# A change to a kernel

A Trainium2 kernel in raw Bass. Each change is traced through the code before it is run; then its result is given, and at the end why.

## The inputs

From the reference program:

~~~python
kernel_name = 'mk_adj_preln_d2_adj_r2_82af00'
~~~

The reference program's inputs, by name, type and shape:

~~~text
x: float32 [4096, 64]
adj: int32 [4096, 4096]
L0_gnn_W: float32 [64, 64]
L0_gnn_a: float32 [128, 1]
L1_gnn_Qw: float32 [64, 512]
L1_gnn_Qb: float32 [512]
L1_gnn_Kw: float32 [64, 512]
L1_gnn_Kb: float32 [512]
L1_gnn_Vw: float32 [64, 512]
L1_gnn_Vb: float32 [512]
L1_gnn_a: float32 [8, 1024, 8]
L1_gnn_Pw: float32 [512, 64]
L1_gnn_Pb: float32 [64]
~~~

## The kernel

This version passes the check below. Parts that the changes do not touch are left out, as marked.

~~~python
from contextlib import ExitStack
import concourse.bass as bass
from concourse import mybir
def two_layer_graph_attention(nc, x, adj, W0, a0, Qw, Qb, Kw, Kb, Vw, Vb, a1, Pw, Pb, out):
    f32 = mybir.dt.float32
    bf16 = mybir.dt.bfloat16
    i8 = mybir.dt.int8
    i32 = mybir.dt.int32
    ALU = mybir.AluOpType
    ACT = mybir.ActivationFunctionType
    AX = mybir.AxisListType
    N, F = x.shape
    P = 128
    NT = N // P
    CH = 512
    NI = N // CH
    IB = CH // P
    KC, _, H = a1.shape
    HD = H * F
    CL = KC + 1
    KH = CL * H
    KHV = KC * H
    DC = HD // P
    NQ = H // 4
    G8 = 8
    NG = NT // G8
    SLOPE = 0.2
    EPS = 1e-5
    ABSENT = 1e30
    x_v = x.rearrange("(t p) f -> p t f", p=P)
    out_v = out.rearrange("(t p) f -> p t f", p=P)
    adj_v = adj.rearrange("(m p) j -> m p j", p=P)
    code_dram = nc.dram_tensor("code_scratch", (NI * P, NT * CH), i8).ap()
    x1_dram = nc.dram_tensor("x1_scratch", (NI * P, IB * F), f32).ap()
    shift_dram = nc.dram_tensor("shift_scratch", (NI * P, IB * KH), f32).ap()
    r_dram = nc.dram_tensor("r_scratch", (KH, N), f32).ap()
    ctx = ExitStack()
    with ctx:
        def sem(name):
            return ctx.enter_context(nc.semaphore(name))
        def sb(scope, name, shape, dt):
            return scope.enter_context(nc.sbuf_tensor(name, shape, dt))
        identF = sb(ctx, "identF", [P, P], f32)
# ... lines 44 to 56 left out
        identB = sb(wsc, "identB", [P, P], bf16)
        onesB = sb(wsc, "onesB", [P, 1], bf16)
        stat = sb(wsc, "stat", [P, 5, NT], f32)
        flagcol = sb(wsc, "flagcol", [P, 4], f32)
        xs = sb(wsc, "xs", [P, NT, F], f32)
        h0 = sb(wsc, "h0", [P, NT, F], f32)
        l0 = ExitStack()
        raw = sb(l0, "raw", [P, IB, N], i32)
        abf = sb(l0, "abf", [P, 2, N], bf16)
        code0 = sb(l0, "code0", [P, NT, CH], i8)
        pos0 = sb(l0, "pos0", [P, NT, CH], i8)
        r0 = sb(l0, "r0", [P, N], f32)
        share0 = sb(l0, "share0", [P, N], f32)
        sq0 = share0[:, 0:NT * F].rearrange("p (t f) -> p t f", f=F)
        h0T = share0[0:F, :]
        T0 = share0[:, 0:4 * CH].rearrange("p (s i) -> p s i", i=CH)
        wh = sb(l0, "wh", [P, NT, F + 2], f32)
        w0s = sb(l0, "w0s", [F, F + 2], f32)
        w0T = sb(l0, "w0T", [F, F], f32)
        a0s = sb(l0, "a0s", [F, 2], f32)
        wrep = sb(l0, "wrep", [F, P], f32)
        W0e = sb(l0, "W0e", [P, NT, F + 1], f32)
        th0 = sb(l0, "th0", [P, NT], f32)
        d0 = sb(l0, "d0", [P, NT], f32)
        dm = sb(l0, "dm", [P, 4], f32)
        whsum = sb(l0, "whsum", [P, F], f32)
        whmean = sb(l0, "whmean", [P, F], f32)
        A0s = sb(l0, "A0s", [F + 1, CH], f32)
        fin0 = sb(l0, "fin0", [P, 4, IB, F], f32)
        den0 = sb(l0, "den0", [P, 4, IB], f32)
        l0.close()
# ... lines 88 to 94 left out
        LL = sb(pre, "LL", [P, NT, KH], f32)
# ... lines 96 to 110 left out
        R = sb(l1, "R", [P, 2, H, CH], f32)
        T = sb(l1, "T", [P, 2, H, CH], f32)
# ... lines 113 to 117 left out
        M = sb(l1, "M", [P, 2, CH], bf16)
        accS = sb(l1, "accS", [P, 6, CH], f32)
        accT = sb(l1, "accT", [P, IB, H, F], f32)
        O = sb(l1, "O", [P, IB, H, F], f32)
# ... lines 122 to 131 left out
        ps = ctx.enter_context(nc.psum_tensor("ps", [P, 8, CH], f32))
# ... lines 133 to 139 left out
        dmax_in, dmax_out, dshift, dexp = sem("dmax_in"), sem("dmax_out"), sem("dshift"), sem("dexp")
        rrow_ps, rrow_z, rrow_done = sem("rrow_ps"), sem("rrow_z"), sem("rrow_done")
        w0_ready, mean_in, mean_ps, mean_sb = sem("w0_ready"), sem("mean_in"), sem("mean_ps"), sem("mean_sb")
        raw_ld = [sem(f"raw_ld{b}") for b in range(IB)]
        cast_done, blk_done, tg_done, ev_done = sem("cast_done"), sem("blk_done"), sem("tg_done"), sem("ev_done")
        pos_done, code_st = sem("pos_done"), sem("code_st")
        t0_made, t0_used = sem("t0_made"), sem("t0_used")
        a0_sb, a0_tr, a0_fin = sem("a0_sb"), sem("a0_tr"), sem("a0_fin")
        flag_ps, flag_sum, flag_tot, flag_done = sem("flag_ps"), sem("flag_sum"), sem("flag_tot"), sem("flag_done")
# ... lines 149 to 167 left out
            def __init__(self, eng, s):
                self.eng, self.s, self.n = eng, s, 0
            def __call__(self, ins):
                self.n += 1
                ins.then_inc(self.s, 1)
                self.eng.wait_ge(self.s, self.n)
        def held(eng, s, value):
            eng.wait_ge(s, value)
            eng.sem_inc(passed, 1)
        def layernorm(dve, link, src, cen, sq, which):
            s, mean, v, rr, t = (stat[:, n, :] for n in range(5))
            def wide(a):
                return a.unsqueeze(2).to_broadcast([P, NT, F])
# ... lines 181 to 199 left out
            def body(I, peeled):
                for e in range(u):
                    for c in range(n):
                        s = e * n + c
                        step(I * (u * n) + s, I * (u * n // 2) + s // 2, I * u + e, c, peeled and s == 0,
                             s % 2, peeled and s < 2)
# ... lines 206 to 209 left out
        def both_paths(eng, engine_type, program):
            eng.wait_ge(flag_done, 1)
            flag = eng.value_load(flagi[0:1, 0:1], min_val=0, max_val=1)
            with eng.If(flag < 1):
                program([0, 1])
            with eng.Else():
                program(list(range(KC)) + [-1])
        block = ctx.enter_context(nc.Block())
        @block.sync
        def _(sp):
            sp.dma_start(xs[:, :, :], x_v).then_inc(ld_x, 16)
            sp.dma_start(w0s[:, 0:F], W0).then_inc(ld_w0, 16)
            for half in range(2):
                sp.dma_start(a0s[:, half:half + 1], a0[half * F:(half + 1) * F, :]).then_inc(ld_w0, 16)
            with sp.Fori(0, NI) as ic:
                for b in range(IB):
                    sp.wait_ge(cast_done, ic * IB + b + 1)
                    sp.dma_start(raw[:, b, :], adj_v[bass.ds(ic * IB + b, 1), :, :].rearrange("a p j -> p (a j)"))\
                        .then_inc(raw_ld[b], 16)
            sp.wait_ge(ln_done, 2)
            sp.dma_start(x1_dram.rearrange("(c p) f -> p c f", p=P),
                         xs[:, :, :].rearrange("p (c b) f -> p c (b f)", b=IB)).then_inc(x1_st, 16)
            sp.wait_ge(rT_done, NI)
            sp.dma_start(r_dram, rT[:, :]).then_inc(rT_st, 16)
            sp.wait_ge(shift_ok, 1)
            sp.dma_start(shift_dram.rearrange("(c p) f -> p c f", p=P),
                         LL[:, :, :].rearrange("p (c b) k -> p c (b k)", b=IB)).then_inc(shift_st, 16)
            sp.wait_ge(x1_st, 16)
            sp.wait_ge(rT_st, 16)
            sp.wait_ge(shift_st, 16)
            sp.wait_ge(code_st, 16 * NI)
            sp.sem_inc(pre_end, 1)
            sp.wait_ge(pre_end, 5)
            def program(kvals):
                n = len(kvals)
                def step(S, half, ic, c, first, par, early):
                    if not early:
                        sp.wait_ge(t_made, (S - 1) * (NT * NQ))
                    k = c
                    sp.dma_start(R[:, par, :, :],
                                 r_dram[k * H:(k + 1) * H, bass.ds(ic * CH, CH)].partition_broadcast(P))\
                        .then_inc(r_ld[par], 16)
                    if c == 0:
                        for hf in range(2):
                            if not first:
                                held(sp, mask_made, S * NT - (1 - hf) * (NT // 2))
                            w = NT // 2
                            sp.dma_start(code[:, hf * w:(hf + 1) * w, :],
                                         code_dram[bass.ds(ic * P, P), hf * w * CH:(hf + 1) * w * CH]
                                         .rearrange("p (t i) -> p t i", t=w)).then_inc(code_ld[hf], 16)
                class_steps(sp, kvals, step, lambda S, ic: None)
            both_paths(sp, "SP", program)
        @block.gpsimd
        def _(pool):
# ... lines 264 to 270 left out
            nc.gpsimd.memset(zerosB[:, :], 0.0).then_inc(consts, 1)
            nc.gpsimd.memset(onesB[:, :], 1.0).then_inc(consts, 1)
            nc.gpsimd.memset(onesF[:, :], 1.0).then_inc(consts, 1)
            for c in range(CL):
                nc.gpsimd.memset(classneg[:, c:c + 1], float(-c if c < KC else 1)).then_inc(consts, 1)
            pool.wait_ge(dmax_in, 1)
            nc.gpsimd.partition_all_reduce(dm[:, 1:2], dm[:, 0:1], P, bass.bass_isa.ReduceOp.max)\
                .then_inc(dmax_out, 1)
            with pool.Fori(0, NI) as ic:
                held(pool, ev_done, (ic + 1) * (IB * NG))
                pool.dma_start(code_dram[bass.ds(ic * P, P), :], code0[:, :, :].rearrange("p t i -> p (t i)"))\
                    .then_inc(code_st, 16)
            pool.wait_ge(flag_sum, 1)
            nc.gpsimd.partition_all_reduce(flagcol[:, 3:4], flagcol[:, 2:3], P, bass.bass_isa.ReduceOp.max)\
                .then_inc(flag_tot, 1)
            pool.wait_ge(pre_end, 5)
            pbase = link.n
            def program(kvals):
                n = len(kvals)
                def stage(S, c, q, u, early=False):
                    jt = q * 2 + u
                    if not early:
                        held(pool, pe_quad, (S * NT + jt - 1) * NQ)
                    dj = dd[:, bass.ds(jt, 1), c * H:(c + 1) * H].rearrange("p a h -> p (a h)")
                    nc.gpsimd.tensor_tensor(Ws[:, u, :, :],
                                            vp[:, bass.ds(jt, 1), :].rearrange("p a (h f) -> p (a h) f", h=H),
                                            dj.unsqueeze(2).to_broadcast([P, H, F]), ALU.mult).then_inc(w_staged, 1)
                    nc.gpsimd.tensor_copy(Ds[:, u, :, :], dj.unsqueeze(2).to_broadcast([P, H, 32]))\
                        .then_inc(w_staged, 1)
                PER = 3 * 2 * IB
                CSTEPS = 20
                def scales(S, ic, c):
                    held(pool, accT_done, S * 6)
                    held(pool, shift_ld, (ic + 1) * 16)
                    L = shift[:, :, c * H:(c + 1) * H]
# ... lines 306 to 308 left out
                    def wide(a):
                        return a.rearrange("p (b h) -> p b h", h=H)
# ... lines 311 to 343 left out
                def merge(S, c, piece, count):
                    A = accT[:, :, :, :].rearrange("p b (q h) f -> p (b q) h f", q=NQ)[:, bass.ds(piece, 1), :, :]\
# ... lines 346 to 348 left out
                    def factor(w):
                        return ab[:, w, :].rearrange("p (a h) -> p a h", h=4)[:, bass.ds(piece, 1), :]\
                            .rearrange("p a h -> p (a h)").unsqueeze(2).to_broadcast([P, 4, F])
# ... lines 352 to 362 left out
                FST = 6
                def finish(ic, ib, count):
                    rb = rden[:, :].rearrange("p (b h) -> p b h", h=H)[:, bass.ds(ib, 1), :]\
                        .rearrange("p a h -> p (a h)").unsqueeze(2).to_broadcast([P, H, F])
                    Ob = O[:, bass.ds(ib, 1), :, :].rearrange("p a h f -> p (a h) f")
                    rs = res[:, bass.ds(ib, 1), :].rearrange("p a f -> p (a f)")
                    xb = x1c[:, bass.ds(ib, 1), :].rearrange("p a f -> p (a f)")
                    t = tmp
                    seq = [lambda: nc.gpsimd.tensor_tensor(t[:, :, :], Ob, rb, ALU.mult),
                           lambda: nc.gpsimd.tensor_tensor(t[:, 0:4, :], t[:, 0:4, :], t[:, 4:8, :], ALU.add),
                           lambda: nc.gpsimd.tensor_tensor(t[:, 0:2, :], t[:, 0:2, :], t[:, 2:4, :], ALU.add),
                           lambda: nc.gpsimd.tensor_tensor(t[:, 0, :], t[:, 0, :], t[:, 1, :], ALU.add),
                           lambda: nc.gpsimd.tensor_tensor(t[:, 0, :], t[:, 0, :], pb[:, :], ALU.add),
                           lambda: nc.gpsimd.tensor_tensor(rs, t[:, 0, :], xb, ALU.add)]
                    for m, f in enumerate(seq):
                        f().then_inc(fstep, 1)
                        held(pool, fstep, count + m + 1)
                def store(ic):
                    pool.dma_start(out_v[:, bass.ds(ic * IB, IB), :], res[:, :, :]).then_inc(out_st, 16)
                def shifts(ic):
                    pool.dma_start(shift[:, :, :].rearrange("p b k -> p (b k)"), shift_dram[bass.ds(ic * P, P), :])\
                        .then_inc(shift_ld, 16)
# ... lines 385 to 415 left out
                def tail(S, ic):
                    pool.dma_start(x1c[:, :, :].rearrange("p b f -> p (b f)"), x1_dram[ic * P:(ic + 1) * P, :])\
                        .then_inc(x1_ld, 16)
                    scales(S, ic, n - 1)
                    with pool.Fori(0, 2 * IB) as q:
                        merge(S, n - 1, q, (S - 1) * PER + q * 3)
                    pool.wait_ge(rden_ok, NI)
                    pool.wait_ge(x1_ld, NI * 16)
                    with pool.Fori(0, IB) as q:
                        finish(ic, q, ic * (FST * IB) + q * FST)
                    store(ic)
                    pool.wait_ge(out_st, NI * 16)
# ... lines 428 to 430 left out
        def _(act):
            link = Chain(act, astep)
            for dst, w, bvec in ((qw, Qw, Qb), (kw, Kw, Kb), (vw, Vw, Vb)):
                act.dma_start(dst[0:F, :], w).then_inc(ld_l1, 16)
                act.dma_start(dst[F:F + 1, :], bvec.unsqueeze(0)).then_inc(ld_l1, 16)
            for k in range(KC):
                act.dma_start(av[:, :, k, :], a1[k].rearrange("(c p) h -> p c h", p=P)).then_inc(ld_l1, 16)
# ... lines 438 to 440 left out
            nc.scalar.activation(stat[:, 4, :], stat[:, 2, :], ACT.Sqrt).then_inc(ln_std, 1)
            act.wait_ge(dshift, 1)
            nc.scalar.activation(th0[:, :], d0[:, :], ACT.Exp, scale=1.0 - SLOPE).then_inc(dexp, 1)
            nc.scalar.activation(W0e[:, :, F], d0[:, :], ACT.Exp, scale=SLOPE).then_inc(dexp, 1)
            for g in range(NI):
                act.wait_ge(rrow_z, g + 1)
                nc.scalar.activation(r0[:, g * CH:(g + 1) * CH], r0[:, g * CH:(g + 1) * CH], ACT.Exp,
                                     scale=-(1.0 - SLOPE)).then_inc(rrow_done, 1)
            def cast(ic, b):
                m = ic * IB + b
                act.wait_ge(raw_ld[b], (ic + 1) * 16)
                act.wait_ge(blk_done, m + 1)
                nc.scalar.activation(abf[:, b % 2, :], raw[:, b, :], ACT.Copy).then_inc(cast_done, 1)
            def positive(ic, b):
                act.wait_ge(ev_done, (ic * IB + b + 1) * NG)
                nc.scalar.activation(pos0[:, :, b * P:(b + 1) * P], code0[:, :, b * P:(b + 1) * P], ACT.Relu)\
                    .then_inc(pos_done, 1)
            act.sem_inc(cast_done, IB)
            with act.Fori(0, NI) as ic:
                cast(ic, 0)
                cast(ic, 1)
                act.wait_ge(t0_made, ic * NT + 1)
                for b in range(IB):
                    positive(ic, b)
                    if b + 2 < IB:
                        cast(ic, b + 2)
            act.wait_ge(elu_in, 1)
            nc.scalar.activation(sq1[:, :, :], sq1[:, :, :], ACT.Exp).then_inc(elu_exp, 1)
            act.wait_ge(ln_var, 2)
            nc.scalar.activation(stat[:, 4, :], stat[:, 2, :], ACT.Sqrt).then_inc(ln_std, 1)
            for g in range(NI):
                act.wait_ge(aT_z, g + 1)
                nc.scalar.activation(rT[:, g * CH:(g + 1) * CH], rT[:, g * CH:(g + 1) * CH], ACT.Exp,
                                     scale=-(1.0 - SLOPE)).then_inc(rT_done, 1)
            act.wait_ge(tab_in, 1)
            nc.scalar.activation(th[:, :, :], bt[:, :, :], ACT.Exp, scale=1.0 - SLOPE).then_inc(tab_exp, 1)
            nc.scalar.activation(dd[:, :, :], bt[:, :, :], ACT.Exp, scale=SLOPE).then_inc(tab_exp, 1)
            act.wait_ge(x1_st, 16)
            for t in range(NT):
                act.wait_ge(vp_ps, t + 1)
                nc.scalar.activation(vp[:, t, :], ps[:, 4 + t % 4, :], ACT.Copy).then_inc(vp_sb, 1)
            act.wait_ge(vp_sb, NT)
            act.wait_ge(tab_exp, 2)
            act.sem_inc(pre_end, 1)
            act.wait_ge(pre_end, 5)
            def program(kvals):
                n = len(kvals)
                def mask(S, c, q, u, early=False):
                    jt = q * 2 + u
                    num = S * NT + jt
                    if not early:
                        act.wait_ge(mask_made, num - 1)
                        held(act, t_made, (num - 1) * NQ)
                    nc.scalar.activation(Mt[:, u, :], code[:, bass.ds(jt, 1), :].rearrange("p a i -> p (a i)"),
                                         ACT.Abs, bias=classneg[:, c:c + 1]).then_inc(abs_done, 1)
                    act.wait_ge(abs_done, num + 1)
                    nc.scalar.activation(M[:, u, :], Mt[:, u, :], ACT.Relu, bias=onesF[:, 0:1], scale=-1.0)\
                        .then_inc(mask_made, 1)
                def factors(ic, c):
                    act.wait_ge(ab_arg, ic * (n - 1) + c)
                    nc.scalar.activation(ab[:, :, :], abarg[:, :, :], ACT.Exp).then_inc(ab_done, 1)
                def transposed_sums(S, b):
                    act.wait_ge(acc_tr, S * 6 + b + 1)
                    tr = ps[:, 6 + b % 2, :].rearrange("p (b c) -> p b c", b=IB)
                    if b % 3 < 2:
                        pair = (b // 3) * 2 + b % 3
                        dst, src = accT[:, :, 2 * pair:2 * pair + 2, :], tr.rearrange("p b (h f) -> p b h f", f=F)
                    else:
                        Q = b // 3
                        dst, src = denT[:, :, Q * 4:Q * 4 + 4], tr.rearrange("p b (h r) -> p b h r", r=32)[:, :, :, 0]
                    nc.scalar.activation(dst, src, ACT.Copy).then_inc(accT_done, 1)
                def evacuate(S, begin=False):
                    act.wait_ge(pe_quad, (S + 1) * (NT * NQ))
                    for b in range(6):
                        if not begin:
                            act.wait_ge(acc_tr, (S - 1) * 6 + b + 1)
                        nc.scalar.activation(accS[:, b, :], ps[:, b, :], ACT.Copy).then_inc(acc_ev, 1)
# ... lines 518 to 543 left out
                def tail(S, ic):
                    evacuate(S - 1)
                    act.wait_ge(merged, (S - 1) * (3 * 2 * IB))
                    for b in range(6):
                        transposed_sums(S - 1, b)
                    factors(ic, n - 1)
# ... lines 550 to 552 left out
        def _(dve):
# ... lines 554 to 559 left out
            nc.vector.tensor_copy(w0s[:, F:F + 2], ps[0:F, 5, 0:2]).then_inc(wa_sb, 1)
            nc.vector.tensor_copy(wrep[:, :], ps[0:F, 5, 0:1].to_broadcast([F, P])).then_inc(wa_sb, 1)
            for g in range(NI):
                dve.wait_ge(hT_ps, g + 1)
                nc.vector.tensor_copy(h0T[:, g * CH:(g + 1) * CH], ps[0:F, g % 4, :]).then_inc(hT_sb, 1)
            for g in range(NI):
                dve.wait_ge(wh_ps, g + 1)
# ... lines 567 to 569 left out
            dve.wait_ge(wh_sb, NI)
            nc.vector.tensor_reduce(dm[:, 0:1], wh[:, :, F + 1], AX.X, ALU.max).then_inc(dmax_in, 1)
            nc.vector.tensor_reduce(whsum[:, :], wh[:, :, 0:F].rearrange("p t f -> p f t"), AX.X, ALU.add)\
                .then_inc(mean_in, 1)
            dve.wait_ge(dmax_out, 1)
            nc.vector.tensor_scalar(d0[:, :], wh[:, :, F + 1], dm[:, 1:2], None, ALU.subtract).then_inc(dshift, 1)
            for g in range(NI):
                dve.wait_ge(rrow_ps, g + 1)
                nc.vector.tensor_scalar(r0[:, g * CH:(g + 1) * CH], ps[:, g % 4, :], dm[:, 1:2], 0.0, ALU.add,
                                        ALU.max).then_inc(rrow_z, 1)
            dve.wait_ge(dexp, 2)
            nc.vector.tensor_tensor(W0e[:, :, 0:F], wh[:, :, 0:F], W0e[:, :, F:F + 1].to_broadcast([P, NT, F]),
                                    ALU.mult).then_inc(w0_ready, 1)
            dve.wait_ge(mean_ps, 1)
            nc.vector.tensor_copy(whmean[:, :], ps[:, 7, 0:F]).then_inc(mean_sb, 1)
            dve.wait_ge(rrow_done, NI)
            dve.wait_ge(mean_sb, 1)
            vbase = link.n
            FIN = 9
            dve.sem_inc(t0_made, 1)
            with dve.Fori(0, NI) as ic:
                for b in range(IB):
                    for g in range(NG):
                        m = (ic * IB + b) * NG + g
                        dve.wait_ge(tg_done, m + 1)
                        src = ps[:, g, :].bitcast(bf16).rearrange("p (t i) -> p t i", i=P)
                        nc.vector.tensor_scalar(code0[:, g * G8:(g + 1) * G8, b * P:(b + 1) * P], src, float(KC - 1),
                                                -1.0, ALU.min, ALU.max).then_inc(ev_done, 1)
                dve.wait_ge(pos_done, (ic + 1) * IB)
                for jt in range(NT):
                    if jt >= 4:
                        dve.wait_ge(t0_used, ic * NT + jt - 2)
                    else:
                        dve.wait_ge(t0_used, ic * NT + 1)
                    nc.vector.scalar_tensor_tensor(out=T0[:, jt % 4, :], in0=r0[:, bass.ds(ic * CH, CH)],
                                                   scalar=th0[:, jt:jt + 1], in1=pos0[:, jt, :], op0=ALU.max,
                                                   op1=ALU.min).then_inc(t0_made, 1)
                dve.wait_ge(t0_used, (ic + 1) * NT + 1)
                dve.wait_ge(code_st, (ic + 1) * 16)
                nc.vector.tensor_copy(A0s[:, :], ps[0:F + 1, 5, :]).then_inc(a0_sb, 1)
                dve.wait_ge(a0_tr, ic + 1)
                at = ps[:, 6, 0:IB * (F + 1)].rearrange("p (b f) -> p b f", f=F + 1)
                dn, pres, absent, rec = (den0[:, m, :] for m in range(4))
                def wide(a):
                    return a.unsqueeze(2).to_broadcast([P, IB, F])
# ... lines 615 to 626 left out
                for m, f in enumerate(seq):
                    f().then_inc(a0_fin, 1)
                    dve.wait_ge(a0_fin, ic * FIN + m + 1)
            dve.wait_ge(code_st, NI * 16)
            dve.wait_ge(flag_ps, 1)
            link(nc.vector.tensor_tensor(flagscr[:, :], ps[:, 4, 0:P], identF[:, :], ALU.mult))
            link(nc.vector.tensor_reduce(flagcol[:, 0:1], flagscr[:, :], AX.X, ALU.add))
# ... lines 634 to 637 left out
            nc.vector.tensor_copy(flagi[:, :], flagcol[:, 3:4]).then_inc(flag_done, 1)
            nc.vector.tensor_scalar(sq1[:, :, :], h0[:, :, :], 0.0, None, ALU.min).then_inc(elu_in, 1)
            link(nc.vector.scalar_tensor_tensor(out=xs[:, :, :], in0=h0[:, :, :], scalar=0.0, in1=xs[:, :, :],
                                                op0=ALU.max, op1=ALU.add))
# ... lines 642 to 690 left out
            def program(kvals):
                n = len(kvals)
                def probs(S, c, par, q, u, early=False):
                    jt = q * 2 + u
                    num = S * NT + jt
                    dve.wait_ge(mask_made, num + 1)
                    for h in range(H):
                        if h % 4 == 0 and not early:
                            dve.wait_ge(pe_quad, (num - 2) * NQ + h // 4 + 1)
                        last = nc.vector.scalar_tensor_tensor(
                            out=T[:, u, h, :], in0=R[:, par, h, :],
                            scalar=th[:, bass.ds(jt, 1), c * H + h:c * H + h + 1].rearrange("p a b -> p (a b)"),
                            in1=M[:, u, :], op0=ALU.max, op1=ALU.mult)
                        if h % 4 == 3:
                            last.then_inc(t_made, 1)
                def recip(S, ic):
                    dve.wait_ge(den_fin, ic + 1)
                    nc.vector.reciprocal(rden[:, :], den[:, :]).then_inc(rden_ok, 1)
                def step(S, half, ic, c, first, par, early):
                    dve.wait_ge(r_ld[par], (half + 1) * 16)
                    probs(S, c, par, 0, 0, first)
                    probs(S, c, par, 0, 1, first)
                    probs(S, c, par, 1, 0)
                    probs(S, c, par, 1, 1)
                    with dve.Fori(1, NT // 4) as q2:
                        for e in range(2):
                            probs(S, c, par, q2 * 2 + e, 0)
                            probs(S, c, par, q2 * 2 + e, 1)
                    if c == 0 and not first:
                        recip(S, ic - 1)
                class_steps(dve, kvals, step, lambda S, ic: recip(S, ic))
            both_paths(dve, "DVE", program)
        @block.tensor
        def _(pe):
# ... lines 725 to 729 left out
            def transposed(src, done, base):
                for g in range(NI):
                    if base + g >= 4:
                        pe.wait_ge(hT_sb, base + g - 3)
                    for b in range(IB):
                        last = nc.tensor.transpose(ps[0:F, g % 4, b * P:(b + 1) * P], src[:, g * IB + b, :],
                                                   identF[:, :])
                    last.then_inc(hT_ps, 1)
            pe.wait_ge(ln_done, 1)
            transposed(h0, ln_done, 0)
            pe.wait_ge(wa_sb, 2)
            for g in range(NI):
# ... lines 742 to 744 left out
                for b in range(IB):
                    t = g * IB + b
                    last = nc.tensor.matmul(ps[:, 4 + g % 4, b * (F + 2):(b + 1) * (F + 2)],
                                            h0T[:, t * P:(t + 1) * P], w0s[:, :], start=True, stop=True)
                last.then_inc(wh_ps, 1)
            for g in range(NI):
                if g >= 4:
# ... lines 752 to 754 left out
            pe.wait_ge(mean_in, 1)
            pe.wait_ge(wh_sb, NI)
            nc.tensor.matmul(ps[:, 7, 0:F], meanmat[:, :], whsum[:, :], start=True, stop=True).then_inc(mean_ps, 1)
            pe.wait_ge(w0_ready, 1)
            pe.wait_ge(rrow_z, NI)
            nc.tensor.matmul(ps[:, 4, 0:P + 1], zerosB[:, 0:P], zerosB[:, :], start=True, stop=False,
                             skip_group_check=True)
            pe.sem_inc(blk_done, 2)
            pe.sem_inc(t0_used, 1)
            with pe.Fori(0, NI) as ic:
                for b in range(IB):
                    pe.wait_ge(cast_done, (ic + 1) * IB + b + 1)
                    for g in range(NG):
                        if b > 0:
                            pe.wait_ge(ev_done, (ic * IB + b - 1) * NG + g + 1)
                        for e in range(G8):
                            j = (g * G8 + e) * P
                            blk = abf[:, b % 2, j:j + P]
                            dst = ps[:, g, :].bitcast(bf16)[:, e * P:(e + 1) * P]
                            last = nc.tensor.transpose(dst, blk, identB[:, :])
                            nc.tensor.matmul(ps[:, 4, 0:P], blk, blk, start=False, stop=False, skip_group_check=True)
                            summed = nc.tensor.matmul(ps[:, 4, P:P + 1], blk, onesB[:, :], start=False, stop=False,
                                                      skip_group_check=True)
                        last.then_inc(tg_done, 1)
                    summed.then_inc(blk_done, 1)
                for jt in range(NT):
                    pe.wait_ge(t0_made, ic * NT + jt + 2)
                    nc.tensor.matmul(ps[0:F + 1, 5, :], W0e[:, jt, :], T0[:, jt % 4, :], start=(jt == 0),
                                     stop=(jt == NT - 1)).then_inc(t0_used, 1)
                pe.wait_ge(a0_sb, ic + 1)
                for b in range(IB):
                    last = nc.tensor.transpose(ps[:, 6, b * (F + 1):(b + 1) * (F + 1)], A0s[:, b * P:(b + 1) * P],
                                               identF[0:F + 1, 0:F + 1])
                last.then_inc(a0_tr, 1)
            nc.tensor.matmul(ps[:, 4, 0:P + 1], zerosB[:, 0:P], zerosB[:, :], start=False, stop=True,
                             skip_group_check=True).then_inc(flag_ps, 1)
            pe.wait_ge(ld_l1, 16 * (6 + KC + 2))
            pe.wait_ge(flag_sum, 1)
            pe.wait_ge(a0_fin, NI * 9)
            for w, bank in ((qw, 4), (kw, 5)):
                for c in range(DC):
                    last = nc.tensor.transpose(ps[:, bank, c * (F + 1):(c + 1) * (F + 1)], w[:, c * P:(c + 1) * P],
                                               identF[0:F + 1, 0:F + 1])
                last.then_inc(wT_ps, 1)
            for h in range(H):
                last = nc.tensor.transpose(ps[0:F, 6 + h // 4, (h % 4) * (F + 1):(h % 4 + 1) * (F + 1)],
                                           vw[:, h * F:(h + 1) * F], identF[0:F + 1, 0:F + 1])
            last.then_inc(wT_ps, 1)
            pe.wait_ge(wT_sb, 4)
            for w, bank, half in ((qT, 4, 0), (kT, 5, 1)):
# ... lines 805 to 847 left out
            def program(kvals):
                n = len(kvals)
                def products(S, q, u, begin, end, first=False):
                    jt = q * 2 + u
                    num = S * NT + jt
                    pe.wait_ge(w_staged, (num + 1) * 2)
                    for Q in range(NQ):
                        pe.wait_ge(t_made, num * NQ + Q + 1)
                        if begin and not first:
                            pe.wait_ge(acc_ev, (S - 1) * 6 + 3 * Q + 3)
                        for hh in range(4):
                            h = 4 * Q + hh
                            p0 = F * (hh % 2)
                            nc.tensor.matmul(ps[p0:p0 + F, 3 * Q + hh // 2, :], Ws[:, u, h, :], T[:, u, h, :],
                                             start=begin, stop=end)
                        for hh in range(4):
                            h = 4 * Q + hh
                            last = nc.tensor.matmul(ps[32 * hh:32 * hh + 32, 3 * Q + 2, :], Ds[:, u, h, :], T[:, u, h, :],
                                                    start=begin, stop=end, tile_position=(0, 32 * hh))
                        last.then_inc(pe_quad, 1)
                def transposed_sums(S, b, skip=False):
                    pe.wait_ge(acc_ev, S * 6 + b + 1)
                    if not skip:
                        pe.wait_ge(accT_done, S * 6 + b - 1)
                    for i in range(IB):
                        last = nc.tensor.transpose(ps[:, 6 + b % 2, i * P:(i + 1) * P],
                                                   accS[:, b, i * P:(i + 1) * P], identF[:, :])
                    last.then_inc(acc_tr, 1)
                def step(S, half, ic, c, first, par, early):
                    for q in range(3):
                        products(S, q, 0, q == 0, False, first)
                        products(S, q, 1, False, False)
                        if not first:
                            for b in (2 * q, 2 * q + 1):
                                transposed_sums(S - 1, b, early and b < 2)
                    products(S, 3, 0, False, False)
                    products(S, 3, 1, False, False)
                    with pe.Fori(2, NT // 4 - 1) as q2:
                        for e in range(2):
                            products(S, q2 * 2 + e, 0, False, False)
                            products(S, q2 * 2 + e, 1, False, False)
                    products(S, NT // 2 - 2, 0, False, False)
                    products(S, NT // 2 - 2, 1, False, False)
                    products(S, NT // 2 - 1, 0, False, False)
                    products(S, NT // 2 - 1, 1, False, True)
                def tail(S, ic):
                    for b in range(6):
                        transposed_sums(S - 1, b)
                class_steps(pe, kvals, step, tail)
            both_paths(pe, "PE", program)
_INS = ['x', 'adj', 'L0_gnn_W', 'L0_gnn_a', 'L1_gnn_Qw', 'L1_gnn_Qb', 'L1_gnn_Kw', 'L1_gnn_Kb', 'L1_gnn_Vw',
        'L1_gnn_Vb', 'L1_gnn_a', 'L1_gnn_Pw', 'L1_gnn_Pb']
def kernel(**inputs):
# ... lines 901 to 906 left out
    for name in _INS:
        a = _np.ascontiguousarray(inputs[name])
        arrays[f"in_{name}"] = a
        args.append(nc.dram_tensor(f"in_{name}", a.shape, _mybir.dt.from_np(a.dtype), kind="ExternalInput").ap())
    shape = arrays["in_x"].shape
    out = nc.dram_tensor("out_0", shape, _mybir.dt.float32, kind="ExternalOutput").ap()
# ... lines 913 to 916 left out
~~~

## The check

Each version is built for the chip and then run in the instruction-level simulator with its race detector on. The run must end, and the outputs must be finite and agree with the reference within bounds. A version can fail by a data race, a semaphore race, a deadlock, NaN or inf, wrong values, a read of memory that it has not written, or a refusal by the build. The simulator fills memory that was never written with NaN and refuses most reads of bytes that still belong to an earlier tile.

## Change 1, to the kernel above

~~~diff
--- before.py
+++ after.py
@@ -24,6 +24,8 @@
     NQ = H // 4
     G8 = 8
     NG = NT // G8
+    GW = G8 * P
+    TS = 8
     SLOPE = 0.2
     EPS = 1e-5
     ABSENT = 1e30
@@ -61,27 +63,30 @@
         xs = sb(wsc, "xs", [P, NT, F], f32)
         h0 = sb(wsc, "h0", [P, NT, F], f32)
         l0 = ExitStack()
-        raw = sb(l0, "raw", [P, IB, N], i32)
-        abf = sb(l0, "abf", [P, 2, N], bf16)
+        raw = sb(l0, "raw", [P, NG, IB, GW], i32)
+        abf = sb(l0, "abf", [P, 2, IB, GW], bf16)
         code0 = sb(l0, "code0", [P, NT, CH], i8)
         pos0 = sb(l0, "pos0", [P, NT, CH], i8)
         r0 = sb(l0, "r0", [P, N], f32)
         share0 = sb(l0, "share0", [P, N], f32)
         sq0 = share0[:, 0:NT * F].rearrange("p (t f) -> p t f", f=F)
         h0T = share0[0:F, :]
-        T0 = share0[:, 0:4 * CH].rearrange("p (s i) -> p s i", i=CH)
+        T0 = share0[:, 0:TS * CH].rearrange("p (s i) -> p s i", i=CH)
         wh = sb(l0, "wh", [P, NT, F + 2], f32)
         w0s = sb(l0, "w0s", [F, F + 2], f32)
         w0T = sb(l0, "w0T", [F, F], f32)
         a0s = sb(l0, "a0s", [F, 2], f32)
         wrep = sb(l0, "wrep", [F, P], f32)
-        W0e = sb(l0, "W0e", [P, NT, F + 1], f32)
+        W0e = sb(l0, "W0e", [P, NT, F], f32)
+        W0d = sb(l0, "W0d", [P, NT, 32], f32)
+        pairI = sb(l0, "pairI", [P, F], f32)
+        sel = sb(l0, "sel", [P, 1], f32)
         th0 = sb(l0, "th0", [P, NT], f32)
         d0 = sb(l0, "d0", [P, NT], f32)
         dm = sb(l0, "dm", [P, 4], f32)
         whsum = sb(l0, "whsum", [P, F], f32)
         whmean = sb(l0, "whmean", [P, F], f32)
-        A0s = sb(l0, "A0s", [F + 1, CH], f32)
+        A0s = sb(l0, "A0s", [P, 2, CH], f32)
         fin0 = sb(l0, "fin0", [P, 4, IB, F], f32)
         den0 = sb(l0, "den0", [P, 4, IB], f32)
         l0.close()
@@ -140,9 +145,9 @@
         dmax_in, dmax_out, dshift, dexp = sem("dmax_in"), sem("dmax_out"), sem("dshift"), sem("dexp")
         rrow_ps, rrow_z, rrow_done = sem("rrow_ps"), sem("rrow_z"), sem("rrow_done")
         w0_ready, mean_in, mean_ps, mean_sb = sem("w0_ready"), sem("mean_in"), sem("mean_ps"), sem("mean_sb")
-        raw_ld = [sem(f"raw_ld{b}") for b in range(IB)]
+        raw_ld = [sem(f"raw_ld{g}") for g in range(NG)]
         cast_done, blk_done, tg_done, ev_done = sem("cast_done"), sem("blk_done"), sem("tg_done"), sem("ev_done")
-        pos_done, code_st = sem("pos_done"), sem("code_st")
+        pos_done, code_st = sem("pos_done"), [sem(f"code_st{g}") for g in range(NG)]
         t0_made, t0_used = sem("t0_made"), sem("t0_used")
         a0_sb, a0_tr, a0_fin = sem("a0_sb"), sem("a0_tr"), sem("a0_fin")
         flag_ps, flag_sum, flag_tot, flag_done = sem("flag_ps"), sem("flag_sum"), sem("flag_tot"), sem("flag_done")
@@ -221,11 +226,16 @@
             sp.dma_start(w0s[:, 0:F], W0).then_inc(ld_w0, 16)
             for half in range(2):
                 sp.dma_start(a0s[:, half:half + 1], a0[half * F:(half + 1) * F, :]).then_inc(ld_w0, 16)
-            with sp.Fori(0, NI) as ic:
-                for b in range(IB):
-                    sp.wait_ge(cast_done, ic * IB + b + 1)
-                    sp.dma_start(raw[:, b, :], adj_v[bass.ds(ic * IB + b, 1), :, :].rearrange("a p j -> p (a j)"))\
-                        .then_inc(raw_ld[b], 16)
+            def load(ic, g):
+                sp.dma_start(raw[:, g, :, :],
+                             adj_v[bass.ds(ic * IB, IB), :, g * GW:(g + 1) * GW].rearrange("b p j -> p b j"))\
+                    .then_inc(raw_ld[g], 16)
+            for g in range(NG):
+                load(0, g)
+            with sp.Fori(1, NI) as ic:
+                for g in range(NG):
+                    sp.wait_ge(cast_done, (ic - 1) * NG + g + 1)
+                    load(ic, g)
             sp.wait_ge(ln_done, 2)
             sp.dma_start(x1_dram.rearrange("(c p) f -> p c f", p=P),
                          xs[:, :, :].rearrange("p (c b) f -> p c (b f)", b=IB)).then_inc(x1_st, 16)
@@ -237,7 +247,8 @@
             sp.wait_ge(x1_st, 16)
             sp.wait_ge(rT_st, 16)
             sp.wait_ge(shift_st, 16)
-            sp.wait_ge(code_st, 16 * NI)
+            for g in range(NG):
+                sp.wait_ge(code_st[g], 16 * NI)
             sp.sem_inc(pre_end, 1)
             sp.wait_ge(pre_end, 5)
             def program(kvals):
@@ -277,9 +288,10 @@
             nc.gpsimd.partition_all_reduce(dm[:, 1:2], dm[:, 0:1], P, bass.bass_isa.ReduceOp.max)\
                 .then_inc(dmax_out, 1)
             with pool.Fori(0, NI) as ic:
-                held(pool, ev_done, (ic + 1) * (IB * NG))
-                pool.dma_start(code_dram[bass.ds(ic * P, P), :], code0[:, :, :].rearrange("p t i -> p (t i)"))\
-                    .then_inc(code_st, 16)
+                for g in range(NG):
+                    held(pool, ev_done, (ic * NG + g + 1) * IB)
+                    pool.dma_start(code_dram[bass.ds(ic * P, P), g * G8 * CH:(g + 1) * G8 * CH],
+                                   code0[:, g * G8:(g + 1) * G8, :].rearrange("p t i -> p (t i)")).then_inc(code_st[g], 16)
             pool.wait_ge(flag_sum, 1)
             nc.gpsimd.partition_all_reduce(flagcol[:, 3:4], flagcol[:, 2:3], P, bass.bass_isa.ReduceOp.max)\
                 .then_inc(flag_tot, 1)
@@ -441,29 +453,37 @@
             nc.scalar.activation(stat[:, 4, :], stat[:, 2, :], ACT.Sqrt).then_inc(ln_std, 1)
             act.wait_ge(dshift, 1)
             nc.scalar.activation(th0[:, :], d0[:, :], ACT.Exp, scale=1.0 - SLOPE).then_inc(dexp, 1)
-            nc.scalar.activation(W0e[:, :, F], d0[:, :], ACT.Exp, scale=SLOPE).then_inc(dexp, 1)
+            nc.scalar.activation(W0d[:, :, 0], d0[:, :], ACT.Exp, scale=SLOPE).then_inc(dexp, 1)
             for g in range(NI):
                 act.wait_ge(rrow_z, g + 1)
                 nc.scalar.activation(r0[:, g * CH:(g + 1) * CH], r0[:, g * CH:(g + 1) * CH], ACT.Exp,
                                      scale=-(1.0 - SLOPE)).then_inc(rrow_done, 1)
-            def cast(ic, b):
-                m = ic * IB + b
-                act.wait_ge(raw_ld[b], (ic + 1) * 16)
-                act.wait_ge(blk_done, m + 1)
-                nc.scalar.activation(abf[:, b % 2, :], raw[:, b, :], ACT.Copy).then_inc(cast_done, 1)
-            def positive(ic, b):
-                act.wait_ge(ev_done, (ic * IB + b + 1) * NG)
-                nc.scalar.activation(pos0[:, :, b * P:(b + 1) * P], code0[:, :, b * P:(b + 1) * P], ACT.Relu)\
+            def cast(ic, g):
+                if not isinstance(ic, int) or ic * NG + g >= 2:
+                    act.wait_ge(blk_done, ic * NG + g - 1)
+                act.wait_ge(raw_ld[g], (ic + 1) * 16)
+                nc.scalar.activation(abf[:, g % 2, :, :], raw[:, g, :, :], ACT.Copy).then_inc(cast_done, 1)
+            def positive(ic, g, begin=False):
+                if not begin:
+                    act.wait_ge(t0_made, (ic - 1) * NT + (g + 1) * G8)
+                act.wait_ge(ev_done, (ic * NG + g + 1) * IB)
+                nc.scalar.activation(pos0[:, g * G8:(g + 1) * G8, :], code0[:, g * G8:(g + 1) * G8, :], ACT.Relu)\
                     .then_inc(pos_done, 1)
-            act.sem_inc(cast_done, IB)
-            with act.Fori(0, NI) as ic:
-                cast(ic, 0)
-                cast(ic, 1)
-                act.wait_ge(t0_made, ic * NT + 1)
-                for b in range(IB):
-                    positive(ic, b)
-                    if b + 2 < IB:
-                        cast(ic, b + 2)
+            cast(0, 0)
+            for g in range(1, NG):
+                cast(0, g)
+                positive(0, g - 1, True)
+            def chunk(ic, second):
+                for g in range(NG):
+                    cast(ic, g)
+                    if g == 0:
+                        positive(ic - 1, NG - 1, second)
+                    else:
+                        positive(ic, g - 1)
+            chunk(1, True)
+            with act.Fori(2, NI) as ic:
+                chunk(ic, False)
+            positive(NI - 1, NG - 1)
             act.wait_ge(elu_in, 1)
             nc.scalar.activation(sq1[:, :, :], sq1[:, :, :], ACT.Exp).then_inc(elu_exp, 1)
             act.wait_ge(ln_var, 2)
@@ -578,35 +598,34 @@
                 nc.vector.tensor_scalar(r0[:, g * CH:(g + 1) * CH], ps[:, g % 4, :], dm[:, 1:2], 0.0, ALU.add,
                                         ALU.max).then_inc(rrow_z, 1)
             dve.wait_ge(dexp, 2)
-            nc.vector.tensor_tensor(W0e[:, :, 0:F], wh[:, :, 0:F], W0e[:, :, F:F + 1].to_broadcast([P, NT, F]),
+            nc.vector.tensor_tensor(W0e[:, :, :], wh[:, :, 0:F], W0d[:, :, 0:1].to_broadcast([P, NT, F]),
                                     ALU.mult).then_inc(w0_ready, 1)
+            nc.vector.tensor_copy(W0d[:, :, 1:32], W0d[:, :, 0:1].to_broadcast([P, NT, 31])).then_inc(w0_ready, 1)
+            nc.vector.tensor_tensor(pairI[:, :], identF[:, 0:F], identF[:, F:2 * F], ALU.add).then_inc(w0_ready, 1)
+            nc.vector.tensor_reduce(sel[:, :], identF[:, :].rearrange("p (a b) -> p a b", b=32)[:, :, 0], AX.X, ALU.add)\
+                .then_inc(w0_ready, 1)
             dve.wait_ge(mean_ps, 1)
             nc.vector.tensor_copy(whmean[:, :], ps[:, 7, 0:F]).then_inc(mean_sb, 1)
             dve.wait_ge(rrow_done, NI)
             dve.wait_ge(mean_sb, 1)
             vbase = link.n
             FIN = 9
-            dve.sem_inc(t0_made, 1)
-            with dve.Fori(0, NI) as ic:
-                for b in range(IB):
-                    for g in range(NG):
-                        m = (ic * IB + b) * NG + g
-                        dve.wait_ge(tg_done, m + 1)
-                        src = ps[:, g, :].bitcast(bf16).rearrange("p (t i) -> p t i", i=P)
-                        nc.vector.tensor_scalar(code0[:, g * G8:(g + 1) * G8, b * P:(b + 1) * P], src, float(KC - 1),
-                                                -1.0, ALU.min, ALU.max).then_inc(ev_done, 1)
-                dve.wait_ge(pos_done, (ic + 1) * IB)
-                for jt in range(NT):
-                    if jt >= 4:
-                        dve.wait_ge(t0_used, ic * NT + jt - 2)
-                    else:
-                        dve.wait_ge(t0_used, ic * NT + 1)
-                    nc.vector.scalar_tensor_tensor(out=T0[:, jt % 4, :], in0=r0[:, bass.ds(ic * CH, CH)],
-                                                   scalar=th0[:, jt:jt + 1], in1=pos0[:, jt, :], op0=ALU.max,
-                                                   op1=ALU.min).then_inc(t0_made, 1)
-                dve.wait_ge(t0_used, (ic + 1) * NT + 1)
-                dve.wait_ge(code_st, (ic + 1) * 16)
-                nc.vector.tensor_copy(A0s[:, :], ps[0:F + 1, 5, :]).then_inc(a0_sb, 1)
+            def evacuate(ic, g, b):
+                dve.wait_ge(tg_done, (ic * NG + g) * IB + b + 1)
+                src = ps[:, b, :].bitcast(bf16).rearrange("p (t i) -> p t i", i=P)
+                nc.vector.tensor_scalar(code0[:, g * G8:(g + 1) * G8, b * P:(b + 1) * P], src, float(KC - 1),
+                                        -1.0, ALU.min, ALU.max).then_inc(ev_done, 1)
+            def probs(ic, jt, begin):
+                if not begin or jt >= TS:
+                    dve.wait_ge(t0_used, ic * NT + jt - TS + 1)
+                nc.vector.scalar_tensor_tensor(out=T0[:, jt % TS, :], in0=r0[:, bass.ds(ic * CH, CH)],
+                                               scalar=th0[:, jt:jt + 1], in1=pos0[:, jt, :], op0=ALU.max,
+                                               op1=ALU.min).then_inc(t0_made, 1)
+            def sums_out(ic):
+                dve.wait_ge(t0_used, (ic + 1) * NT)
+                nc.vector.tensor_copy(A0s[:, 0, :], ps[:, 5, :]).then_inc(a0_sb, 1)
+                nc.vector.tensor_copy(A0s[:, 1, :], ps[:, 7, :]).then_inc(a0_sb, 1)
+            def finish(ic):
                 dve.wait_ge(a0_tr, ic + 1)
                 at = ps[:, 6, 0:IB * (F + 1)].rearrange("p (b f) -> p b f", f=F + 1)
                 dn, pres, absent, rec = (den0[:, m, :] for m in range(4))
@@ -627,7 +646,31 @@
                 for m, f in enumerate(seq):
                     f().then_inc(a0_fin, 1)
                     dve.wait_ge(a0_fin, ic * FIN + m + 1)
-            dve.wait_ge(code_st, NI * 16)
+            for g in range(NG):
+                for b in range(IB):
+                    evacuate(0, g, b)
+            def chunk(ic, second, edges=True):
+                for g in range(NG):
+                    dve.wait_ge(pos_done, (ic - 1) * NG + g + 1)
+                    if edges:
+                        dve.wait_ge(code_st[g], ic * 16)
+                    for b in range(IB):
+                        if edges:
+                            evacuate(ic, g, b)
+                        if g == 0 and b == 1 and not second:
+                            sums_out(ic - 2)
+                        for e in range(G8 // IB):
+                            probs(ic - 1, g * G8 + b * (G8 // IB) + e, second)
+                        if g == 1 and b == 0 and not second:
+                            finish(ic - 2)
+            chunk(1, True)
+            with dve.Fori(2, NI) as ic:
+                chunk(ic, False)
+            chunk(NI, False, edges=False)
+            sums_out(NI - 1)
+            finish(NI - 1)
+            for g in range(NG):
+                dve.wait_ge(code_st[g], NI * 16)
             dve.wait_ge(flag_ps, 1)
             link(nc.vector.tensor_tensor(flagscr[:, :], ps[:, 4, 0:P], identF[:, :], ALU.mult))
             link(nc.vector.tensor_reduce(flagcol[:, 0:1], flagscr[:, :], AX.X, ALU.add))
@@ -755,37 +798,68 @@
             pe.wait_ge(mean_in, 1)
             pe.wait_ge(wh_sb, NI)
             nc.tensor.matmul(ps[:, 7, 0:F], meanmat[:, :], whsum[:, :], start=True, stop=True).then_inc(mean_ps, 1)
-            pe.wait_ge(w0_ready, 1)
+            pe.wait_ge(w0_ready, 4)
+            pe.wait_ge(mean_sb, 1)
             pe.wait_ge(rrow_z, NI)
             nc.tensor.matmul(ps[:, 4, 0:P + 1], zerosB[:, 0:P], zerosB[:, :], start=True, stop=False,
                              skip_group_check=True)
-            pe.sem_inc(blk_done, 2)
-            pe.sem_inc(t0_used, 1)
-            with pe.Fori(0, NI) as ic:
+            def edges_T(ic, g, b):
+                if b == 0:
+                    pe.wait_ge(cast_done, ic * NG + g + 1)
+                if not isinstance(ic, int) or ic * NG + g > 0:
+                    pe.wait_ge(ev_done, (ic * NG + g - 1) * IB + b + 1)
+                for e in range(G8):
+                    blk = abf[:, g % 2, b, e * P:(e + 1) * P]
+                    last = nc.tensor.transpose(ps[:, b, :].bitcast(bf16)[:, e * P:(e + 1) * P], blk, identB[:, :])
+                    nc.tensor.matmul(ps[:, 4, 0:P], blk, blk, start=False, stop=False, skip_group_check=True)
+                    summed = nc.tensor.matmul(ps[:, 4, P:P + 1], blk, onesB[:, :], start=False, stop=False,
+                                              skip_group_check=True)
+                last.then_inc(tg_done, 1)
+                if b == IB - 1:
+                    summed.then_inc(blk_done, 1)
+            def products0(ic, jq, begin):
+                pe.wait_ge(t0_made, ic * NT + jq * 4 + 4)
+                if jq == 0 and not begin:
+                    pe.wait_ge(a0_sb, ic * 2)
+                for e in range(4):
+                    jt = jq * 4 + e
+                    p0 = F * (e % 2)
+                    nc.tensor.matmul(ps[p0:p0 + F, 5, :], W0e[:, jt, :], T0[:, jt % TS, :], start=(jt < 2),
+                                     stop=(jt >= NT - 2))
+                for e in range(4):
+                    jt = jq * 4 + e
+                    nc.tensor.matmul(ps[32 * e:32 * e + 32, 7, :], W0d[:, jt, :], T0[:, jt % TS, :], start=(jt < 4),
+                                     stop=(jt >= NT - 4), tile_position=(0, 32 * e)).then_inc(t0_used, 1)
+            def sums_T(ic):
+                pe.wait_ge(a0_sb, (ic + 1) * 2)
                 for b in range(IB):
-                    pe.wait_ge(cast_done, (ic + 1) * IB + b + 1)
-                    for g in range(NG):
-                        if b > 0:
-                            pe.wait_ge(ev_done, (ic * IB + b - 1) * NG + g + 1)
-                        for e in range(G8):
-                            j = (g * G8 + e) * P
-                            blk = abf[:, b % 2, j:j + P]
-                            dst = ps[:, g, :].bitcast(bf16)[:, e * P:(e + 1) * P]
-                            last = nc.tensor.transpose(dst, blk, identB[:, :])
-                            nc.tensor.matmul(ps[:, 4, 0:P], blk, blk, start=False, stop=False, skip_group_check=True)
-                            summed = nc.tensor.matmul(ps[:, 4, P:P + 1], blk, onesB[:, :], start=False, stop=False,
-                                                      skip_group_check=True)
-                        last.then_inc(tg_done, 1)
-                    summed.then_inc(blk_done, 1)
-                for jt in range(NT):
-                    pe.wait_ge(t0_made, ic * NT + jt + 2)
-                    nc.tensor.matmul(ps[0:F + 1, 5, :], W0e[:, jt, :], T0[:, jt % 4, :], start=(jt == 0),
-                                     stop=(jt == NT - 1)).then_inc(t0_used, 1)
-                pe.wait_ge(a0_sb, ic + 1)
+                    o = b * (F + 1)
+                    nc.tensor.matmul(ps[:, 6, o:o + F], A0s[:, 0, b * P:(b + 1) * P], pairI[:, :], start=True,
+                                     stop=True)
+                    last = nc.tensor.matmul(ps[:, 6, o + F:o + F + 1], A0s[:, 1, b * P:(b + 1) * P], sel[:, :],
+                                            start=True, stop=True)
+                last.then_inc(a0_tr, 1)
+            for g in range(NG):
                 for b in range(IB):
-                    last = nc.tensor.transpose(ps[:, 6, b * (F + 1):(b + 1) * (F + 1)], A0s[:, b * P:(b + 1) * P],
-                                               identF[0:F + 1, 0:F + 1])
-                last.then_inc(a0_tr, 1)
+                    edges_T(0, g, b)
+            def chunk(ic, second, edges=True):
+                for g in range(NG):
+                    for b in range(IB):
+                        if edges:
+                            edges_T(ic, g, b)
+                        u = g * IB + b
+                        if u == 0 and not second:
+                            products0(ic - 2, NT // 4 - 1, False)
+                        if u == 3 and not second:
+                            sums_T(ic - 2)
+                        if u % 2 == 0 and u > 0:
+                            products0(ic - 1, u // 2 - 1, second)
+            chunk(1, True)
+            with pe.Fori(2, NI) as ic:
+                chunk(ic, False)
+            chunk(NI, False, edges=False)
+            products0(NI - 1, NT // 4 - 1, False)
+            sums_T(NI - 1)
             nc.tensor.matmul(ps[:, 4, 0:P + 1], zerosB[:, 0:P], zerosB[:, :], start=False, stop=True,
                              skip_group_check=True).then_inc(flag_ps, 1)
             pe.wait_ge(ld_l1, 16 * (6 + KC + 2))
~~~

### Trace

1. The diff, hunk by hunk.
 - Constants: `GW`, `TS = 8`.
 - Buffers: `raw` becomes [P, NG, IB, GW], `abf` [P, 2, IB, GW], `T0` eight slots of `share0`; `W0e` loses its last column; `W0d`, `pairI`, `sel` are new; `A0s` is [P, 2, CH].
 - Semaphores: `raw_ld` and `code_st` become lists per group.
 - SP: loads go by column group, the first NG ungated.
 - Pool: stores go by group.
 - ACT: `cast`, `positive` by group, pipelined over chunks.
 - DVE: builds the new constants; `evacuate`, `probs`, `sums_out`, `finish` interleaved.
 - PE: `edges_T` on banks 0–3, sums on banks 5 and 7, `sums_T` on bank 6.

2. Sizes. Transposes filled banks `g` below bank 4, so NG is at most 4, and `if g >= 4` on chunk loops points to more than four chunks. N = 4096 fits: NT 32, NI 8, NG 4, IB 4, with F 64. `T0` needs 8·512 = 4096 columns, exactly `share0`. `raw` stays 65,536 B per partition and `abf` 16,384 B. Growth is 4096 + 256 + 4 + 2048 − 128 = 6276 B. The l0 block comes to about 178.5 kB, plus 16 KiB for `xs` and `h0`; the rest of the total sits in omitted declarations and cannot be formed.

3. Loads. Can two loads share one semaphore in flight? `load(ic, g)` waits `cast_done >= (ic-1)*NG+g+1`, that is `cast(ic-1, g)` finished, and that cast waited `raw_ld[g] >= ic*16`. For ic=1, g=0 the value is 1; for ic=7, g=3 it is 28. One DMA per semaphore, and `raw[:, g]` has been read. The removed `sem_inc(cast_done, IB)` leaves a single incrementer. The ungated loads write a fresh buffer.

4. `abf` slots. Cast number m = ic·4+g uses slot m%2 and waits `blk_done >= m-1`, so block m−2 is done. m=2 waits 1; m=4 waits 3; m=31 waits 30. `blk_done` sits on the last matmul of b=3, and matmuls complete in program order. Closed.

5. Banks 0–3. `edges_T(m, b)` waits `ev_done >= (m-1)*4+b+1`, precisely the previous evacuation of bank b; `evacuate` waits `tg_done >= m*4+b+1`. Eight bf16 blocks fill 2 KiB. For m=0, `rrow_z >= NI` frees these banks. Bank 4 has PE alone until `flag_ps`.

6. `code0` and `pos0`. Does `evacuate(ic, g)` overwrite values still being read? DVE first waits `pos_done >= (ic-1)*4+g+1` and `code_st[g] >= ic*16`. `positive(ic, g)` overwrites `pos0` after `t0_made >= (ic-1)*32+(g+1)*8`, all eight old readers. In `chunk(2, False)`, `positive(1, 3)` waits 32, the end of chunk 0. Pool waits `(ic*NG+g+1)*IB`, and the column ranges match the later loads by halves of `code_dram`. All ordered.

7. `T0` ring. `probs(ic, jt)` waits `t0_used >= ic*32+jt-7`. Chunk 0, jt=8 waits 1; chunk 1, jt=0 waits 25, index 24. The bank 7 matmul that increments follows the bank 5 reader of the same slot in PE order. The old initial `t0_used` gate is gone; DVE has already waited all `wh_sb` and `rrow_ps`, so the reads of `h0T` in those products are behind it. The previous `t0_made` offset of 1 is dropped on every side: `products0` waits `ic*32+jq*4+4`.

8. Accumulation. Bank 5 takes even jt on partitions 0–63 and odd on 64–127; `start=(jt < 2)` opens each half once. Bank 7 takes four 32-partition column tiles, `start=(jt < 4)`. The Trainium skill on PSUM says a first matmul clears the bank on the quadrants it writes, so one half does not clear the other. Output partitions match the column tiles. Reuse: jq 0 waits `a0_sb >= ic*2`, both copies of chunk ic−1. Initially bank 7 is guarded by `mean_sb >= 1`, and bank 5 by `wh_sb`.

9. New constants. `pairI` has ones at f and f+64, so A0s[:, 0]ᵀ·pairI adds the two halves. `sel` has ones at rows 0, 32, 64, 96; every row of a strip in bank 7 is the same sum because `W0d[:, :, 1:32]` copies column 0, so one row of each is counted. ACT writes column 0 before `dexp >= 2`. `identF` reaches DVE through PE transposes signalled by `hT_ps`. PE waits `w0_ready >= 4`, all four increments on DVE. Operands are fp32 in SBUF and legal.

10. Bank 6 and `A0s`. Can `sums_T(ic)` overwrite bank 6 before `finish(ic-1)` has read it? `sums_T(ic)` waits both increments of `sums_out(ic)`, and DVE issues that in the following chunk after `finish(ic-1)`, whose every step waits `a0_fin`. In reverse, `sums_out(ic)` overwrites `A0s` after `finish(ic-1)` waited `a0_tr >= ic`. Output columns remain 65 per block.

11. Deadlock, middle chunk c.
 - PE u=0 needs chunk c−2's last probabilities, made in DVE chunk c−1.
 - DVE u=0 needs used index 24, 25 of chunk c−2, from quad 6 at PE u=14 earlier.
 - DVE u=1 `sums_out(c-2)` needs quad 7, at PE u=0.
 - PE u=2 quad 0 needs jt 0–3 (DVE u=1) and the copies (DVE u=1).
 - `finish` at DVE u=4 needs PE u=3.
 - In general DVE unit u needs used index 2u−7, whose quad PE ran at least one unit earlier, and quad k needs only DVE unit 2k+1.
 - ACT: `cast(c, 2)` follows `positive(c, 0)`, which needs DVE group 0 of chunk c; PE needs that cast only at u=8. `positive(c-1, 3)` comes after `cast(c, 0)`, before DVE group 3 needs it.
 No cycle appears.

12. Ends. First: chunk 0 evacuates without probabilities, and `second` skips the ic−2 work. Last: `chunk(NI, edges=False)` handles quads 0–6 of chunk 7, then quad 7 and `sums_T(7)`; DVE runs `sums_out(7)`, which waits 256, and `finish(7)`. ACT's `positive(7, 3)` gives `pos_done` 32. Every chunk is covered once.

13. Overlay of l0 afterwards. DVE holds all `pos_done`, all `code_st[g]`, `flag_ps` and `a0_fin` before its later writes; PE's reads precede `flag_ps` or are behind `a0_tr`. The middle of `finish` and later setup are omitted; whether they use a name once defined in the loop body cannot be read.

14. Weighing. The riskiest access is the interleaved reuse of banks 5 and 7, closed by `pe.wait_ge(a0_sb, ic * 2)`. Ring counts, bank ownership and liveness all closed. Remaining risk is the unformed space total and omitted lines. The forecast is a pass.

Verdict before the run: it passes the check (chance of passing: 81 in 100).

### Result

The version passed the check.

## Why change 1 passed

A near version failed with a semaphore race:

~~~text
SemaphoreRace: DVE (I-23387) waits for semaphore $138 code_st >= 16, which can be met by Pool (I-487) (incremented it to 16) and also by Pool (I-505) (incremented it to 48): on hardware the wait may pass after either.
~~~

From that version to this one:

~~~diff
--- before.py
+++ after.py
@@ -148,5 +148,5 @@
         raw_ld = [sem(f"raw_ld{g}") for g in range(NG)]
         cast_done, blk_done, tg_done, ev_done = sem("cast_done"), sem("blk_done"), sem("tg_done"), sem("ev_done")
-        pos_done, code_st = sem("pos_done"), sem("code_st")
+        pos_done, code_st = sem("pos_done"), [sem(f"code_st{g}") for g in range(NG)]
         t0_made, t0_used = sem("t0_made"), sem("t0_used")
         a0_sb, a0_tr, a0_fin = sem("a0_sb"), sem("a0_tr"), sem("a0_fin")
@@ -248,5 +248,6 @@
             sp.wait_ge(rT_st, 16)
             sp.wait_ge(shift_st, 16)
-            sp.wait_ge(code_st, 16 * NI * NG)
+            for g in range(NG):
+                sp.wait_ge(code_st[g], 16 * NI)
             sp.sem_inc(pre_end, 1)
             sp.wait_ge(pre_end, 5)
@@ -291,5 +292,5 @@
                     held(pool, ev_done, (ic * NG + g + 1) * IB)
                     pool.dma_start(code_dram[bass.ds(ic * P, P), g * G8 * CH:(g + 1) * G8 * CH],
-                                   code0[:, g * G8:(g + 1) * G8, :].rearrange("p t i -> p (t i)")).then_inc(code_st, 16)
+                                   code0[:, g * G8:(g + 1) * G8, :].rearrange("p t i -> p (t i)")).then_inc(code_st[g], 16)
             pool.wait_ge(flag_sum, 1)
             nc.gpsimd.partition_all_reduce(flagcol[:, 3:4], flagcol[:, 2:3], P, bass.bass_isa.ReduceOp.max)\
@@ -653,5 +654,5 @@
                     dve.wait_ge(pos_done, (ic - 1) * NG + g + 1)
                     if edges:
-                        dve.wait_ge(code_st, ((ic - 1) * NG + g + 1) * 16)
+                        dve.wait_ge(code_st[g], ic * 16)
                     for b in range(IB):
                         if edges:
@@ -669,5 +670,6 @@
             sums_out(NI - 1)
             finish(NI - 1)
-            dve.wait_ge(code_st, NI * NG * 16)
+            for g in range(NG):
+                dve.wait_ge(code_st[g], NI * 16)
             dve.wait_ge(flag_ps, 1)
             link(nc.vector.tensor_tensor(flagscr[:, :], ps[:, 4, 0:P], identF[:, :], ALU.mult))
~~~

The place most easily broken is the reuse of `code0`: four stores per chunk leave Pool, each gated only by `held(pool, ev_done, (ic * NG + g + 1) * IB)`, that is 4, 8, 12, 16 in chunk 0. None of a chunk's four waits for another of them, so several can be in flight. With one `code_st`, DVE's first wait was `((ic - 1) * NG + g + 1) * 16` = 16 at ic = 1, g = 0. The message shows it could be met by I-487 (to 16) or I-505 (to 48, likely the third store). DVE could then overwrite group 0 of `code0` while its store still reads.

`[sem(f"code_st{g}") for g in range(NG)]` with `dve.wait_ge(code_st[g], ic * 16)` prevents this. Store (1, 0) needs `ev_done` 20; those evacuations come after `code_st[0] >= 16`. Each semaphore thus has one store in flight, and the next cannot start before the wait on the last has passed.

The rule, one semaphore per in-flight slot, is in the Trainium skill on DMA; the message reports a wait for 16 that either of two stores sharing `code_st` can meet. The run covers the simulator, not a chip.

Bank reuse, the `T0` ring and the `abf` slots are closed by their printed waits.

The trace in hindsight. The forecast was right. Steps 4 to 12 carried it, and these of the trace's numbers hold when recounted: 6276 B growth in step 2, 25 for `T0` at chunk 1 in step 7, 256 at the end in step 12. Step 6 is incomplete: it checked that `code_st[g]` guards `code0`, but did not ask whether stores share a semaphore in flight, the question step 3 asked for `raw_ld`. The near version failed there; step 14 named banks 5 and 7 instead. Step 2 inferred N = 4096 and could not form the space total; step 13 rested on left-out lines. The pass settles that the kernel fits and that the later setup builds and gives right values in the simulator.

To carry over. When one DMA per pass is split into several that can be in flight together, check that each increment of a wait's semaphore that the wait does not count is ordered after that wait or after the increments that it counts.
